# Vector-engine schedule of the top-MLP stages over the last interaction steps

A Trainium2 kernel in raw Bass, reviewed for correctness before it was run.

## The reference

~~~python
import numpy as np
import jax
import jax.numpy as jnp
def _softmax(x, axis=-1):
    return jax.nn.softmax(x, axis=axis)
def _gelu(x):
    return jax.nn.gelu(x, approximate=True)
def _silu(x):
    return jax.nn.silu(x)
def _sigmoid(x):
    return jax.nn.sigmoid(x)
def _layernorm(x, axis=-1, eps=1e-05):
    m = jnp.mean(x, axis=axis, keepdims=True)
    v = jnp.var(x, axis=axis, keepdims=True)
    return (x - m) / jnp.sqrt(v + eps)
def _scatter_add(tgt, idx, src, axis=0):
    return tgt.at[idx].add(src)
def _segment_sum(src, seg, n):
    return jax.ops.segment_sum(src, seg, n)
kernel_name = 'mk_dlrm_tower_d1_rec_r8_cfe735'
def setup_inputs(seed: int=0):
    np.random.seed(seed)
    _w = jnp.asarray
    def _rec_inputs():
        import jax
        import jax.numpy as jnp
        _tk = jax.random.key(seed)
        dense_ctx = jax.random.normal(jax.random.fold_in(_tk, 190), (512, 16), jnp.float32)
        ids = jnp.stack([jax.random.randint(jax.random.fold_in(_tk, 200 + f), (512,), 0, v, jnp.int32) for f, v in enumerate([1250, 125000, 12500, 12500, 12500, 125000, 125000, 12500, 1000, 1250, 1250, 125000, 1250, 1000, 1000, 12500, 125000, 1250, 12500, 125000, 1000, 125000, 1250, 1250, 125000, 1250, 12500, 125000, 125000, 1250, 125000, 12500, 125000, 125000, 1250, 125000, 1000, 1000, 12500, 12500, 12500, 12500, 1000, 1250, 1000, 1250, 1000, 1250, 1000, 12500])], axis=1)
        tbl_0 = 0.05 * jax.random.normal(jax.random.fold_in(_tk, 500 + 0), (1250, 16), jnp.float32)
        tbl_1 = 0.05 * jax.random.normal(jax.random.fold_in(_tk, 500 + 1), (125000, 16), jnp.float32)
        tbl_2 = 0.05 * jax.random.normal(jax.random.fold_in(_tk, 500 + 2), (12500, 16), jnp.float32)
        tbl_3 = 0.05 * jax.random.normal(jax.random.fold_in(_tk, 500 + 3), (12500, 16), jnp.float32)
        tbl_4 = 0.05 * jax.random.normal(jax.random.fold_in(_tk, 500 + 4), (12500, 16), jnp.float32)
        tbl_5 = 0.05 * jax.random.normal(jax.random.fold_in(_tk, 500 + 5), (125000, 16), jnp.float32)
        tbl_6 = 0.05 * jax.random.normal(jax.random.fold_in(_tk, 500 + 6), (125000, 16), jnp.float32)
        tbl_7 = 0.05 * jax.random.normal(jax.random.fold_in(_tk, 500 + 7), (12500, 16), jnp.float32)
        tbl_8 = 0.05 * jax.random.normal(jax.random.fold_in(_tk, 500 + 8), (1000, 16), jnp.float32)
        tbl_9 = 0.05 * jax.random.normal(jax.random.fold_in(_tk, 500 + 9), (1250, 16), jnp.float32)
        tbl_10 = 0.05 * jax.random.normal(jax.random.fold_in(_tk, 500 + 10), (1250, 16), jnp.float32)
        tbl_11 = 0.05 * jax.random.normal(jax.random.fold_in(_tk, 500 + 11), (125000, 16), jnp.float32)
        tbl_12 = 0.05 * jax.random.normal(jax.random.fold_in(_tk, 500 + 12), (1250, 16), jnp.float32)
        tbl_13 = 0.05 * jax.random.normal(jax.random.fold_in(_tk, 500 + 13), (1000, 16), jnp.float32)
        tbl_14 = 0.05 * jax.random.normal(jax.random.fold_in(_tk, 500 + 14), (1000, 16), jnp.float32)
        tbl_15 = 0.05 * jax.random.normal(jax.random.fold_in(_tk, 500 + 15), (12500, 16), jnp.float32)
        tbl_16 = 0.05 * jax.random.normal(jax.random.fold_in(_tk, 500 + 16), (125000, 16), jnp.float32)
        tbl_17 = 0.05 * jax.random.normal(jax.random.fold_in(_tk, 500 + 17), (1250, 16), jnp.float32)
        tbl_18 = 0.05 * jax.random.normal(jax.random.fold_in(_tk, 500 + 18), (12500, 16), jnp.float32)
        tbl_19 = 0.05 * jax.random.normal(jax.random.fold_in(_tk, 500 + 19), (125000, 16), jnp.float32)
        tbl_20 = 0.05 * jax.random.normal(jax.random.fold_in(_tk, 500 + 20), (1000, 16), jnp.float32)
        tbl_21 = 0.05 * jax.random.normal(jax.random.fold_in(_tk, 500 + 21), (125000, 16), jnp.float32)
        tbl_22 = 0.05 * jax.random.normal(jax.random.fold_in(_tk, 500 + 22), (1250, 16), jnp.float32)
        tbl_23 = 0.05 * jax.random.normal(jax.random.fold_in(_tk, 500 + 23), (1250, 16), jnp.float32)
        tbl_24 = 0.05 * jax.random.normal(jax.random.fold_in(_tk, 500 + 24), (125000, 16), jnp.float32)
        tbl_25 = 0.05 * jax.random.normal(jax.random.fold_in(_tk, 500 + 25), (1250, 16), jnp.float32)
        tbl_26 = 0.05 * jax.random.normal(jax.random.fold_in(_tk, 500 + 26), (12500, 16), jnp.float32)
        tbl_27 = 0.05 * jax.random.normal(jax.random.fold_in(_tk, 500 + 27), (125000, 16), jnp.float32)
        tbl_28 = 0.05 * jax.random.normal(jax.random.fold_in(_tk, 500 + 28), (125000, 16), jnp.float32)
        tbl_29 = 0.05 * jax.random.normal(jax.random.fold_in(_tk, 500 + 29), (1250, 16), jnp.float32)
        tbl_30 = 0.05 * jax.random.normal(jax.random.fold_in(_tk, 500 + 30), (125000, 16), jnp.float32)
        tbl_31 = 0.05 * jax.random.normal(jax.random.fold_in(_tk, 500 + 31), (12500, 16), jnp.float32)
        tbl_32 = 0.05 * jax.random.normal(jax.random.fold_in(_tk, 500 + 32), (125000, 16), jnp.float32)
        tbl_33 = 0.05 * jax.random.normal(jax.random.fold_in(_tk, 500 + 33), (125000, 16), jnp.float32)
        tbl_34 = 0.05 * jax.random.normal(jax.random.fold_in(_tk, 500 + 34), (1250, 16), jnp.float32)
        tbl_35 = 0.05 * jax.random.normal(jax.random.fold_in(_tk, 500 + 35), (125000, 16), jnp.float32)
        tbl_36 = 0.05 * jax.random.normal(jax.random.fold_in(_tk, 500 + 36), (1000, 16), jnp.float32)
        tbl_37 = 0.05 * jax.random.normal(jax.random.fold_in(_tk, 500 + 37), (1000, 16), jnp.float32)
        tbl_38 = 0.05 * jax.random.normal(jax.random.fold_in(_tk, 500 + 38), (12500, 16), jnp.float32)
        tbl_39 = 0.05 * jax.random.normal(jax.random.fold_in(_tk, 500 + 39), (12500, 16), jnp.float32)
        tbl_40 = 0.05 * jax.random.normal(jax.random.fold_in(_tk, 500 + 40), (12500, 16), jnp.float32)
        tbl_41 = 0.05 * jax.random.normal(jax.random.fold_in(_tk, 500 + 41), (12500, 16), jnp.float32)
        tbl_42 = 0.05 * jax.random.normal(jax.random.fold_in(_tk, 500 + 42), (1000, 16), jnp.float32)
        tbl_43 = 0.05 * jax.random.normal(jax.random.fold_in(_tk, 500 + 43), (1250, 16), jnp.float32)
        tbl_44 = 0.05 * jax.random.normal(jax.random.fold_in(_tk, 500 + 44), (1000, 16), jnp.float32)
        tbl_45 = 0.05 * jax.random.normal(jax.random.fold_in(_tk, 500 + 45), (1250, 16), jnp.float32)
        tbl_46 = 0.05 * jax.random.normal(jax.random.fold_in(_tk, 500 + 46), (1000, 16), jnp.float32)
        tbl_47 = 0.05 * jax.random.normal(jax.random.fold_in(_tk, 500 + 47), (1250, 16), jnp.float32)
        tbl_48 = 0.05 * jax.random.normal(jax.random.fold_in(_tk, 500 + 48), (1000, 16), jnp.float32)
        tbl_49 = 0.05 * jax.random.normal(jax.random.fold_in(_tk, 500 + 49), (12500, 16), jnp.float32)
        _rk = jax.random.fold_in(_tk, 7)
        W_top1 = 0.0283866 * jax.random.normal(jax.random.fold_in(_tk, 801), (1241, 512), jnp.float32)
        W_top2 = 0.0441942 * jax.random.normal(jax.random.fold_in(_tk, 802), (512, 256), jnp.float32)
        W_top3 = 0.0625 * jax.random.normal(jax.random.fold_in(_tk, 803), (256, 1), jnp.float32)
        b_top1 = jnp.zeros((512,), jnp.float32)
        b_top2 = jnp.zeros((256,), jnp.float32)
        return (dense_ctx, ids, tbl_0, tbl_1, tbl_2, tbl_3, tbl_4, tbl_5, tbl_6, tbl_7, tbl_8, tbl_9, tbl_10, tbl_11, tbl_12, tbl_13, tbl_14, tbl_15, tbl_16, tbl_17, tbl_18, tbl_19, tbl_20, tbl_21, tbl_22, tbl_23, tbl_24, tbl_25, tbl_26, tbl_27, tbl_28, tbl_29, tbl_30, tbl_31, tbl_32, tbl_33, tbl_34, tbl_35, tbl_36, tbl_37, tbl_38, tbl_39, tbl_40, tbl_41, tbl_42, tbl_43, tbl_44, tbl_45, tbl_46, tbl_47, tbl_48, tbl_49, W_top1, b_top1, W_top2, b_top2, W_top3)
    dense_ctx, ids, tbl_0, tbl_1, tbl_2, tbl_3, tbl_4, tbl_5, tbl_6, tbl_7, tbl_8, tbl_9, tbl_10, tbl_11, tbl_12, tbl_13, tbl_14, tbl_15, tbl_16, tbl_17, tbl_18, tbl_19, tbl_20, tbl_21, tbl_22, tbl_23, tbl_24, tbl_25, tbl_26, tbl_27, tbl_28, tbl_29, tbl_30, tbl_31, tbl_32, tbl_33, tbl_34, tbl_35, tbl_36, tbl_37, tbl_38, tbl_39, tbl_40, tbl_41, tbl_42, tbl_43, tbl_44, tbl_45, tbl_46, tbl_47, tbl_48, tbl_49, W_top1, b_top1, W_top2, b_top2, W_top3 = _rec_inputs()
    def _L0_rec_setup():
        import jax, jax.numpy as jnp
        import numpy as np
        _NUM_FIELDS = 50
        _I_IDX, _J_IDX = np.triu_indices(_NUM_FIELDS, k=1)
        key = jax.random.key(seed)
        x = jax.random.normal(key, (2048, _NUM_FIELDS, 16), dtype=jnp.float32)
        return {'x': x}
    _L0_rec_all = _L0_rec_setup()
    _L0_rec_in = {k: v for k, v in _L0_rec_all.items() if k in ()}
    del _L0_rec_all
    return {'dense_ctx': dense_ctx, 'ids': ids, 'tbl_0': tbl_0, 'tbl_1': tbl_1, 'tbl_2': tbl_2, 'tbl_3': tbl_3, 'tbl_4': tbl_4, 'tbl_5': tbl_5, 'tbl_6': tbl_6, 'tbl_7': tbl_7, 'tbl_8': tbl_8, 'tbl_9': tbl_9, 'tbl_10': tbl_10, 'tbl_11': tbl_11, 'tbl_12': tbl_12, 'tbl_13': tbl_13, 'tbl_14': tbl_14, 'tbl_15': tbl_15, 'tbl_16': tbl_16, 'tbl_17': tbl_17, 'tbl_18': tbl_18, 'tbl_19': tbl_19, 'tbl_20': tbl_20, 'tbl_21': tbl_21, 'tbl_22': tbl_22, 'tbl_23': tbl_23, 'tbl_24': tbl_24, 'tbl_25': tbl_25, 'tbl_26': tbl_26, 'tbl_27': tbl_27, 'tbl_28': tbl_28, 'tbl_29': tbl_29, 'tbl_30': tbl_30, 'tbl_31': tbl_31, 'tbl_32': tbl_32, 'tbl_33': tbl_33, 'tbl_34': tbl_34, 'tbl_35': tbl_35, 'tbl_36': tbl_36, 'tbl_37': tbl_37, 'tbl_38': tbl_38, 'tbl_39': tbl_39, 'tbl_40': tbl_40, 'tbl_41': tbl_41, 'tbl_42': tbl_42, 'tbl_43': tbl_43, 'tbl_44': tbl_44, 'tbl_45': tbl_45, 'tbl_46': tbl_46, 'tbl_47': tbl_47, 'tbl_48': tbl_48, 'tbl_49': tbl_49, 'W_top1': W_top1, 'b_top1': b_top1, 'W_top2': W_top2, 'b_top2': b_top2, 'W_top3': W_top3}
def reference(dense_ctx, ids, tbl_0, tbl_1, tbl_2, tbl_3, tbl_4, tbl_5, tbl_6, tbl_7, tbl_8, tbl_9, tbl_10, tbl_11, tbl_12, tbl_13, tbl_14, tbl_15, tbl_16, tbl_17, tbl_18, tbl_19, tbl_20, tbl_21, tbl_22, tbl_23, tbl_24, tbl_25, tbl_26, tbl_27, tbl_28, tbl_29, tbl_30, tbl_31, tbl_32, tbl_33, tbl_34, tbl_35, tbl_36, tbl_37, tbl_38, tbl_39, tbl_40, tbl_41, tbl_42, tbl_43, tbl_44, tbl_45, tbl_46, tbl_47, tbl_48, tbl_49, W_top1, b_top1, W_top2, b_top2, W_top3):
    import jax
    import jax.numpy as jnp
    def _L0_rec_ref(x):
        import jax, jax.numpy as jnp
        import numpy as np
        _NUM_FIELDS = 50
        _I_IDX, _J_IDX = np.triu_indices(_NUM_FIELDS, k=1)
        gram = jnp.einsum('bid,bjd->bij', x, x)
        return gram[:, _I_IDX, _J_IDX]
    e = jnp.stack([tbl_0[ids[:, 0]], tbl_1[ids[:, 1]], tbl_2[ids[:, 2]], tbl_3[ids[:, 3]], tbl_4[ids[:, 4]], tbl_5[ids[:, 5]], tbl_6[ids[:, 6]], tbl_7[ids[:, 7]], tbl_8[ids[:, 8]], tbl_9[ids[:, 9]], tbl_10[ids[:, 10]], tbl_11[ids[:, 11]], tbl_12[ids[:, 12]], tbl_13[ids[:, 13]], tbl_14[ids[:, 14]], tbl_15[ids[:, 15]], tbl_16[ids[:, 16]], tbl_17[ids[:, 17]], tbl_18[ids[:, 18]], tbl_19[ids[:, 19]], tbl_20[ids[:, 20]], tbl_21[ids[:, 21]], tbl_22[ids[:, 22]], tbl_23[ids[:, 23]], tbl_24[ids[:, 24]], tbl_25[ids[:, 25]], tbl_26[ids[:, 26]], tbl_27[ids[:, 27]], tbl_28[ids[:, 28]], tbl_29[ids[:, 29]], tbl_30[ids[:, 30]], tbl_31[ids[:, 31]], tbl_32[ids[:, 32]], tbl_33[ids[:, 33]], tbl_34[ids[:, 34]], tbl_35[ids[:, 35]], tbl_36[ids[:, 36]], tbl_37[ids[:, 37]], tbl_38[ids[:, 38]], tbl_39[ids[:, 39]], tbl_40[ids[:, 40]], tbl_41[ids[:, 41]], tbl_42[ids[:, 42]], tbl_43[ids[:, 43]], tbl_44[ids[:, 44]], tbl_45[ids[:, 45]], tbl_46[ids[:, 46]], tbl_47[ids[:, 47]], tbl_48[ids[:, 48]], tbl_49[ids[:, 49]]], axis=1)
    z = _L0_rec_ref(e)
    z = z.reshape(z.shape[0], -1)
    h = jnp.concatenate([z, dense_ctx], axis=1)
    h = jnp.maximum(h @ W_top1 + b_top1, 0.0)
    h = jnp.maximum(h @ W_top2 + b_top2, 0.0)
    y = h @ W_top3
    return y
_drawn_inputs = setup_inputs
def setup_inputs(seed=0):
    import zlib
    import numpy as np
    out = dict(_drawn_inputs(seed))
    spreads = {'b_top1': (0.0, 0.1), 'b_top2': (0.0, 0.1)}
    factors = {'tbl_0': 5.194,
     'tbl_1': 5.133,
     'tbl_2': 4.317,
     'tbl_3': 4.329,
     'tbl_4': 4.764,
     'tbl_5': 4.834,
     'tbl_6': 4.26,
     'tbl_7': 4.505,
     'tbl_8': 4.934,
     'tbl_9': 4.732,
     'tbl_10': 4.399,
     'tbl_11': 4.782,
     'tbl_12': 4.333,
     'tbl_13': 4.519,
     'tbl_14': 4.888,
     'tbl_15': 4.597,
     'tbl_16': 4.927,
     'tbl_17': 4.387,
     'tbl_18': 4.62,
     'tbl_19': 4.872,
     'tbl_20': 4.442,
     'tbl_21': 4.658,
     'tbl_22': 4.802,
     'tbl_23': 4.651,
     'tbl_24': 4.275,
     'tbl_25': 4.503,
     'tbl_26': 4.425,
     'tbl_27': 4.958,
     'tbl_28': 4.51,
     'tbl_29': 5.003,
     'tbl_30': 5.211,
     'tbl_31': 5.676,
     'tbl_32': 4.678,
     'tbl_33': 4.458,
     'tbl_34': 5.459,
     'tbl_35': 4.473,
     'tbl_36': 4.781,
     'tbl_37': 4.456,
     'tbl_38': 4.57,
     'tbl_39': 4.355,
     'tbl_40': 4.688,
     'tbl_41': 4.655,
     'tbl_42': 4.658,
     'tbl_43': 4.423,
     'tbl_44': 4.31,
     'tbl_45': 4.79,
     'tbl_46': 4.552,
     'tbl_47': 4.17,
     'tbl_48': 4.658,
     'tbl_49': 4.716}
    for name, (base, spread) in spreads.items():
        noise = np.random.default_rng([zlib.crc32(name.encode()), seed]).standard_normal(out[name].shape)
        drawn = base * np.exp(spread * noise) if base else spread * noise
        out[name] = jnp.asarray(drawn.astype(out[name].dtype))
    for name, factor in factors.items():
        out[name] = (out[name] * factor).astype(out[name].dtype)
    return out
~~~

## The kernel before

This version deadlocked:

~~~text
DeadlockException: Deadlock detected!
simulate(): machine quiescent with 10 timeline(s) still parked — deadlock:
  core 0 I-1384: parked on SemWait { wait: SyncWait { sync_type: semaphore, id: 142, ant_name: Some("turned"), wait_mode: sem_ge_imm, wait_value: Some(13), wait_reg: None }, receive_overhead_ns: 8 }
  core 0 I-1386: parked on DeviceAcquire { device: Engine { engine: Activation, component: WAIT_STAGE }, role: OTHER, parts: DeviceParts { mask: 65535, mode: 0 } }
  core 0 I-1387: parked on DeviceAcquire { device: Engine { engine: Activation, component: WAIT_STAGE }, role: OTHER, parts: DeviceParts { mask: 65535, mode: 0 } }
  core 0 I-1388: parked on DeviceAcquire { device: Engine { engine: Activation, component: WAIT_STAGE }, role: OTHER, parts: DeviceParts { mask: 65535, mode: 0 } }
  core 0 I-1389: parked on DeviceAcquire { device: Engine { engine: Activation, component: WAIT_STAGE }, role: OTHER, parts: DeviceParts { mask: 65535, mode: 0 } }
  core 0 I-1391: parked on DeviceAcquire { device: Engine { engine: Activation, component: WAIT_STAGE }, role: OTHER, parts: DeviceParts { mask: 65535, mode: 0 } }
  core 0 I-1640: parked on SemWait { wait: SyncWait { sync_type: semaphore, id: 144, ant_name: Some("xt_ready"), wait_mode: sem_ge_imm, wait_value: Some(15), wait_reg: None }, receive_overhead_ns: 11 }
[cut]
~~~

~~~python
import numpy as np
import concourse.bass as bass
from concourse import mybir
from contextlib import ExitStack
P = 128
FIELDS, DIM, BATCH = 50, 16, 512
GROUPS = P // DIM
LOWER = 5
LOCALS = BATCH // GROUPS
STEP = 4
STEPS = LOCALS // STEP
PER_STEP = STEP * GROUPS
GATHERED = 27
PICKED = FIELDS - GATHERED
LOW = 8
SHORT, LONG = 1000, 1250
SHORTS = 10
LONGS = PICKED - SHORTS
TABS = PICKED + LONGS
QUAD = 32
PER = 6
BATCHES = [range(g, min(g + PER, PICKED)) for g in range(0, PICKED, PER)]
LAST_ROWS = STEP * GATHERED
BLOCKS = -(-(STEPS - 1) * LAST_ROWS // P) + 1
BLOCK_OF = [-(-(k + 1) * LAST_ROWS // P) - 1 for k in range(STEPS - 1)] + [BLOCKS - 1]
AHEAD = 11
H1, H2 = 512, 256
MS = H1 // P
K1 = 13
SETS = {"A": (0, 13), "B": (13, 26), "C": (26, 39), "D": (39, 50)}
LEFT = list(range(0, 50)) + list(range(0, 13))
RIGHT = list(range(13, 50)) + list(range(26, 50))
RCOL = 64
BANDS = {"A": (0, LEFT[0:39]), "D": (39, LEFT[39:63]),
         "B": (RCOL, RIGHT[0:37]), "C": (RCOL + 37, RIGHT[37:61])}
NL, NR = len(LEFT), len(RIGHT)
COLS = 13
WL, WR = 24, 26
SPARE = 125
CHUNKS = [range(0, 4), range(4, 8), range(8, 11), range(11, 13), range(13, 14), range(14, 15), range(15, 16)]
TAB_PARTS = [slice(0, 9), slice(9, PICKED), slice(PICKED, TABS)]
def field_order(sizes):
    order = sorted(range(len(sizes)), key=lambda f: (-sizes[f], f))
    return order[:GATHERED] + sorted(order[GATHERED:], key=lambda f: (sizes[f], f))
def w1_rows(order):
    pair, n = {}, 0
    for i in range(FIELDS):
        for j in range(i + 1, FIELDS):
            pair[(i, j)] = n
            n += 1
    rows = np.full((P, K1), -1, np.int64)
    for name, (lo, hi) in SETS.items():
        first, members = BANDS[name]
        for c in range(hi - lo):
            for r, m in enumerate(members):
                a, b = order[m], order[lo + c]
                key = (min(a, b), max(a, b))
                if key in pair:
                    rows[first + r, c] = pair.pop(key)
    assert not pair
    for k in range(DIM + 1):
        rows[SPARE + k % 3, k // 3] = n + k
    return rows
C_ID, C_FOLD, C_MASK, C_Q, C_QB, C_H, C_ALL = 0, 128, 192, 200, 202, 204, 205
def constants():
    c = np.zeros((P, C_ALL), np.float32)
    p = np.arange(P)
    c[:, C_ID:C_ID + P] = np.eye(P)
    for odd in range(2):
        c[p, C_FOLD + QUAD * odd + DIM * odd + p % DIM] = 1
    c[p, C_MASK + p // DIM] = 1
    c[:, C_Q], c[:, C_Q + 1] = p, -p
    c[:, C_QB], c[:, C_QB + 1] = P + p % QUAD, -(P + p % QUAD)
    c[:, C_H] = p // DIM
    return c
def build(nc, table, idx, offs, picked_ids, tabs_in, const_in, rest_in, zrow_in, corner_in, w1_in, w2_in, b2_in,
          w3_in, scratch, out):
    fp32, f32r = mybir.dt.float32, mybir.dt.float32r
    i32, u8 = mybir.dt.int32, mybir.dt.uint8
    ALU, ACT, AX = mybir.AluOpType, mybir.ActivationFunctionType, mybir.AxisListType
    with ExitStack() as ctx:
        def sb(name, shape, dt=fp32):
            return ctx.enter_context(nc.sbuf_tensor(name, shape, dt))
        def ps(name, shape):
            return ctx.enter_context(nc.psum_tensor(name, shape, fp32))
        def sem(name):
            return ctx.enter_context(nc.semaphore(name))
        ids = sb("ids", [P, BLOCKS * GROUPS], i32)
        off = sb("off", [P, BLOCKS * GROUPS], i32)
        rows = sb("rows", [P, BLOCKS * GROUPS], i32)
        emb = sb("emb", [P, BLOCKS, GROUPS * DIM])
        const = sb("const", [P, C_ALL])
        NF = PICKED * BATCH // P
        pid = sb("pid", [P, NF], i32)
        qh32 = sb("qh32", [P, 2, NF], i32)
        qh8 = sb("qh8", [P, 2, NF], u8)
        QB = -(-LONGS // 4)
        qb = sb("qb", [P, QB, BATCH], u8)
        w1 = sb("w1", [P, K1, H1])
        qh = w1[:, :, :].rearrange("p k n -> p (k n)").bitcast(u8)[:, 0:2 * PICKED * BATCH]
        qh = qh.rearrange("p (a f b) -> p a f b", a=2, b=BATCH)
        hi = sb("hi", [P, TABS, P], f32r)
        lo = sb("lo", [P, TABS, P], f32r)
        NOH, NMK = 4, 2 * PER
        onehot = sb("onehot", [P, NOH, BATCH], f32r)
        onehot_b = sb("onehot_b", [P, 2, BATCH], f32r)
        apart = sb("apart", [P, 2, BATCH])
        masked = sb("masked", [P, NMK, BATCH])
        flat = sb("flat", [P, (BLOCKS - 1) * P])
        xt = sb("xt", [P, STEPS, STEP, P])
        NBD = 2
        bd = sb("bd", [P, NBD, GROUPS, STEP, FIELDS])
        z = sb("z", [P, K1, BATCH])
        w2 = sb("w2", [P, MS, H2])
        b2 = sb("b2", [P, H2])
        w3 = sb("w3", [P, H2])
        h1 = sb("h1", [P, H1])
        h1s = sb("h1s", [P, MS, 64])
        h1t = sb("h1t", [P, MS, P])
        h2 = sb("h2", [P, H2])
        h2w = sb("h2w", [P, H2])
        y = sb("y", [P, len(CHUNKS)])
        tabs = z[:, :, :].rearrange("p k b -> p (k b)")[:, 0:TABS * P].rearrange("p (g x) -> p g x", x=P)
        tr = ps("tr", [P, P])
        gram = ps("gram", [P, 2, STEP, 256])
        h1p = ps("h1p", [P, H1])
        h1tp = ps("h1tp", [P, MS, P])
        h2p = ps("h2p", [P, 512])
        pick = gram[:, :, :, :].rearrange("p a b n -> p (a b n)").rearrange("p (s n) -> p s n", n=BATCH)
        sums = [h1p[:, :], h1tp[:, :, :].rearrange("p m b -> p (m b)"), h2p[:, :], h1p[:, :]]
        ids_here, rows_ready = sem("ids_here"), sem("rows_ready")
        const_here, pid_here = sem("const_here"), sem("pid_here")
        tabs_here = [sem(f"tabs_here{i}") for i in range(3)]
        split, qh_ready, scratch_ready = sem("split"), sem("qh_ready"), sem("scratch_ready")
        qh_here = [sem(f"qh_here{i}") for i in range(len(BATCHES))]
        qb_here = sem("qb_here")
        hi_ready, lo_ready = sem("hi_ready"), sem("lo_ready")
        even_ready, odd_ready, onehot_b_ready = sem("even_ready"), sem("odd_ready"), sem("onehot_b_ready")
        apart_ready = sem("apart_ready")
        picked, masked_ready = sem("picked"), sem("masked_ready")
        summed, small_ready = sem("summed"), sem("small_ready")
        rest_here, w1_here, w2_here = sem("rest_here"), sem("w1_here"), sem("w2_here")
        gathered = [sem(f"gathered{j}") for j in range(BLOCKS)]
        turned, flat_ready, xt_ready = sem("turned"), sem("flat_ready"), sem("xt_ready")
        bd_low, bd_high, h1_added = sem("bd_low"), sem("bd_high"), sem("h1_added")
        gram_ready, z_d, z_c, z_a, z_b = [sem(n) for n in ("gram_ready", "z_d", "z_c", "z_a", "z_b")]
        h1_ready, h1_copied, h1_turned, h1t_ready = sem("h1_ready"), sem("h1_copied"), sem("h1_turned"), sem("h1t_ready")
        h2_ready, h2_biased, y_ready, stored = sem("h2_ready"), sem("h2_biased"), sem("y_ready"), sem("stored")
        block = ctx.enter_context(nc.Block())
        def samples(c):
            return len(CHUNKS[c]) * PER_STEP
        def gram_at(first, n, k, width, at, cols):
            v = gram[first:first + n, k % 2, :, 0:GROUPS * width]
            return v.rearrange("p b (o j) -> p b o j", j=width)[:, :, :, at:at + cols]
        def z_at(first, n, k, cols):
            v = z[first:first + n, 0:cols, k * PER_STEP:(k + 1) * PER_STEP]
            return v.rearrange("p c (b o) -> p b o c", o=GROUPS)
        @block.gpsimd
        def _(pool):
            pool.wait_ge(rows_ready, 1)
            for k in range(BLOCKS):
                for o in range(GROUPS):
                    n = k * GROUPS + o
                    pool.indirect_dma_start(
                        out=emb[:, k, o * DIM:(o + 1) * DIM], out_offset=None, in_=table[:, :],
                        in_offset=bass.IndirectOffsetOnAxis(ap=rows[:, n:n + 1], axis=0)).then_inc(gathered[k], 16)
        @block.sync
        def _(sp):
            sp.dma_start(ids[:, :], idx).then_inc(ids_here, 16)
            sp.dma_start(off[:, :], offs).then_inc(ids_here, 16)
            sp.wait_ge(qh_ready, 1)
            sp.dma_start(scratch.rearrange("a (p x) -> p a x", p=P), qh8[:, :, :]).then_inc(scratch_ready, 16)
            sp.wait_ge(scratch_ready, 16)
            fields = scratch.rearrange("a (f b) -> a f b", b=BATCH)
            for i, f in enumerate(BATCHES):
                f = slice(f[0], f[-1] + 1)
                sp.dma_start(qh[:, :, f, :], fields[:, f, :].partition_broadcast(P)).then_inc(qh_here[i], 16)
                if i < 2:
                    sp.dma_start(tabs[:, TAB_PARTS[i + 1], :], tabs_in[:, TAB_PARTS[i + 1], :]).then_inc(tabs_here[i + 1], 16)
                if i == 0:
                    for j in range(P // QUAD):
                        own = fields[0, SHORTS + j:PICKED:4, :]
                        sp.dma_start(qb[QUAD * j:QUAD * (j + 1), 0:own.shape[0], :],
                                     own.partition_broadcast(QUAD)).then_inc(qb_here, 16)
            sp.wait_ge(lo_ready, 3)
            sp.dma_start(z[SPARE:P, :, :], rest_in).then_inc(rest_here, 16)
            sp.dma_start(z[NL:NL + 1, :, :], zrow_in).then_inc(rest_here, 16)
            sp.dma_start(z[39:NL, 11:13, :], corner_in).then_inc(rest_here, 16)
            sp.dma_start(w2[:, :, :], w2_in).then_inc(w2_here, 16)
            sp.dma_start(b2[:, :], b2_in.partition_broadcast(P)).then_inc(w2_here, 16)
            sp.dma_start(w3[:, :], w3_in.partition_broadcast(P)).then_inc(w2_here, 16)
            sp.wait_ge(masked_ready, PICKED)
            for part in (slice(0, 4), slice(4, 8), slice(8, K1)):
                sp.dma_start(w1[:, part, :], w1_in[:, part, :]).then_inc(w1_here, 16)
            for c, steps in enumerate(CHUNKS):
                sp.wait_ge(y_ready, c + 1)
                at = steps[0] * PER_STEP
                sp.dma_start(out[at:at + samples(c), :], y[0:samples(c), c:c + 1]).then_inc(stored, 16)
            sp.wait_ge(stored, 16 * len(CHUNKS))
        @block.tensor
        def _(pe):
            def pick_rows(g):
                pe.wait_ge(odd_ready if g % 2 else even_ready, g // 2 + 1)
                pe.wait_ge(lo_ready, 1 if g < 9 else 2 if g < SHORTS else 3)
                if g >= 4:
                    pe.wait_ge(masked_ready, g - 3)
                terms = [(hi, g, onehot[:, g % NOH, :]), (lo, g, onehot[:, g % NOH, :])]
                if g >= SHORTS:
                    b = g - SHORTS
                    pe.wait_ge(onehot_b_ready, b // 4 + 1)
                    terms += [(hi, PICKED + b, onehot_b[:, b // 4 % 2, :]), (lo, PICKED + b, onehot_b[:, b // 4 % 2, :])]
                for i, (part, at, moving) in enumerate(terms):
                    mm = nc.tensor.matmul(pick[:, g % 4, :], part[:, at, :], moving,
                                          start=i == 0, stop=i == len(terms) - 1)
                mm.then_inc(picked, 1)
            def add_up(t):
                n = len(BATCHES[t])
                pe.wait_ge(masked_ready, BATCHES[t][-1] + 1)
                if t == 3:
                    pe.wait_ge(small_ready, 1)
                first = t % 2 * PER
                for odd in range(2):
                    for j in range(GROUPS // 2):
                        o = 2 * j + odd
                        mm = nc.tensor.matmul(
                            sums[t][QUAD * j:QUAD * (j + 1), 0:n * LOCALS],
                            const[:, C_FOLD + QUAD * odd:C_FOLD + QUAD * (odd + 1)],
                            masked[:, first:first + n, o * LOCALS:(o + 1) * LOCALS], start=odd == 0, stop=odd == 1)
                mm.then_inc(summed, 1)
            def top1(c, blocks):
                n = samples(c)
                at = CHUNKS[c][0] * PER_STEP
                if blocks[0] == 0:
                    pe.wait_ge(z_a, CHUNKS[c][-1] + 1)
                    pe.wait_ge(z_b, CHUNKS[c][-1] + 1)
                    if c:
                        pe.wait_ge(h1_copied, c)
                    else:
                        pe.wait_ge(w1_here, 48)
                        pe.wait_ge(rest_here, 48)
                ways = P // n
                for k in blocks:
                    w = k % ways
                    mm = nc.tensor.matmul(h1p[n * w:n * (w + 1), :], z[:, k, at:at + n], w1[:, k, :],
                                          start=k < ways, stop=k + ways >= K1)
                if blocks[-1] == K1 - 1:
                    mm.then_inc(h1_ready, 1)
            def turn(c):
                pe.wait_ge(h1_copied, c + 1)
                if c:
                    pe.wait_ge(h1t_ready, c)
                for m in range(MS):
                    mm = nc.tensor.transpose(h1tp[:, m, :], h1[:, m * P:(m + 1) * P], const[:, C_ID:C_ID + P])
                mm.then_inc(h1_turned, 1)
            def top2(c):
                n = samples(c)
                if c == 0:
                    pe.wait_ge(w2_here, 48)
                else:
                    pe.wait_ge(h2_biased, c)
                pe.wait_ge(h1t_ready, c + 1)
                for m in range(MS):
                    mm = nc.tensor.matmul(h2p[0:n, 0:H2], h1t[:, m, 0:n], w2[:, m, :], start=m == 0, stop=m == MS - 1)
                mm.then_inc(h2_ready, 1)
            def turn_step(k):
                j = BLOCK_OF[k]
                if k and j == BLOCK_OF[k - 1]:
                    return
                pe.wait_ge(gathered[j], 16 * GROUPS)
                if j:
                    pe.wait_ge(flat_ready, j)
                nc.tensor.transpose(tr[:, :], emb[:, j, :], const[:, C_ID:C_ID + P]).then_inc(turned, 1)
            def multiply(k):
                pe.wait_ge(bd_low, k + 1)
                pe.wait_ge(bd_high, k + 1)
                if k >= 2:
                    pe.wait_ge(z_a, k - 1)
                    pe.wait_ge(z_b, k - 1)
                for b in range(STEP):
                    nc.tensor.matmul(gram[0:NL, k % 2, b, 0:GROUPS * WL], xt[:, k, b, 0:NL],
                                     bd[:, k % NBD, :, b, FIELDS - WL:FIELDS], start=True, stop=True)
                    mm = nc.tensor.matmul(gram[RCOL:RCOL + NR, k % 2, b, 0:GROUPS * WR], xt[:, k, b, RCOL:RCOL + NR],
                                          bd[:, k % NBD, :, b, 0:WR], start=True, stop=True)
                mm.then_inc(gram_ready, 1)
            pe.wait_ge(const_here, 16)
            for g in range(PICKED):
                pick_rows(g)
                if g % PER == 1 and g > PER:
                    add_up(g // PER - 1)
            add_up(len(BATCHES) - 1)
            middle = {7: [(turn, 0)], 11: [(turn, 1)], 13: [(turn, 2), (top1, 3, range(K1))],
                      14: [(top1, 4, range(K1))], 15: [(top1, 5, range(K1))]}
            after = {4: [(top1, 0, range(0, 5))], 5: [(top1, 0, range(5, 9))], 6: [(top1, 0, range(9, K1))],
                     7: [(top2, 0)],
                     8: [(top1, 1, range(0, 5))], 9: [(top1, 1, range(5, 9))], 10: [(top1, 1, range(9, K1))],
                     11: [(top2, 1), (top1, 2, range(0, 5))], 12: [(top1, 2, range(5, K1))],
                     13: [(top2, 2), (turn, 3), (top2, 3)], 14: [(turn, 4), (top2, 4)],
                     15: [(turn, 5), (top1, 6, range(K1)), (top2, 5), (turn, 6), (top2, 6)]}
            turn_step(0)
            for k in range(STEPS):
                if k > AHEAD:
                    turn_step(k)
                elif k < AHEAD:
                    turn_step(k + 1)
                for stage, *what in middle.get(k, []):
                    stage(*what)
                multiply(k)
                for stage, *what in after.get(k, []):
                    stage(*what)
        @block.scalar
        def _(act):
            act.dma_start(pid[:, :], picked_ids).then_inc(pid_here, 16)
            act.dma_start(const[:, :], const_in).then_inc(const_here, 16)
            act.dma_start(tabs[:, TAB_PARTS[0], :], tabs_in[:, TAB_PARTS[0], :]).then_inc(tabs_here[0], 16)
            def tables(i):
                act.wait_ge(tabs_here[i], 16)
                nc.scalar.copy(hi[:, TAB_PARTS[i], :], tabs[:, TAB_PARTS[i], :]).then_inc(hi_ready, 1)
            made = []
            def one_hot(dst, q, minus, ready):
                n, i = dst.shape[0], len(made)
                if i >= 2:
                    act.wait_ge(*made[i - 2])
                nc.scalar.activation(apart[0:n, i % 2, :], q, ACT.Abs, bias=const[0:n, minus:minus + 1]).then_inc(apart_ready, 1)
                act.wait_ge(apart_ready, i + 1)
                nc.scalar.activation(dst, apart[0:n, i % 2, :], ACT.Relu, bias=1.0, scale=-1.0).then_inc(ready, 1)
                made.append((ready, 1 + sum(m[0] is ready for m in made)))
            def place_sums(t):
                act.wait_ge(summed, t + 1)
                n, at = len(BATCHES[t]), BATCHES[t][0]
                src = sums[t][:, 0:n * LOCALS].rearrange("p (f b) -> p b f", b=LOCALS)
                for to in (GATHERED, RCOL + GATHERED - 13, RCOL + 37 + GATHERED - 26):
                    dst = xt[:, :, :, to + at:to + at + n].rearrange("p k b f -> p (k b) f")
                    cp = nc.scalar.copy(dst, src)
                cp.then_inc(small_ready, 1)
            tables(0)
            act.wait_ge(const_here, 16)
            for g in range(0, PICKED, 2):
                if g % PER == 0:
                    act.wait_ge(qh_here[g // PER], 16)
                if g in (2, 4):
                    tables(g // 2)
                if g >= SHORTS and (g - SHORTS) % 4 == 0:
                    b = (g - SHORTS) // 4
                    if b == 0:
                        act.wait_ge(qb_here, 64)
                    if b >= 2:
                        act.wait_ge(picked, SHORTS + 4 * (b - 1))
                    n = QUAD * min(4, LONGS - 4 * b)
                    one_hot(onehot_b[0:n, b % 2, :], qb[0:n, b, :], C_QB + 1, onehot_b_ready)
                if g >= NOH:
                    act.wait_ge(picked, g - NOH + 1)
                one_hot(onehot[:, g % NOH, :], qh[:, 0, g, :], C_Q + 1, even_ready)
                if g % PER == 4 and g > PER:
                    place_sums(g // PER - 1)
            for t in range(len(BATCHES)):
                if PER * (t + 1) + 4 >= PICKED:
                    place_sums(t)
            def lay_out(k):
                j = BLOCK_OF[k]
                new = k == 0 or j > BLOCK_OF[k - 1]
                if new:
                    act.wait_ge(turned, j + 1)
                if j < BLOCKS - 1:
                    if new:
                        nc.scalar.copy(flat[:, j * P:(j + 1) * P], tr[:, :]).then_inc(flat_ready, 1)
                    act.wait_ge(flat_ready, j + 1)
                    src = flat[:, k * LAST_ROWS:(k + 1) * LAST_ROWS]
                else:
                    src = tr[:, 0:LAST_ROWS]
                src = src.rearrange("p (b f) -> p b f", f=GATHERED)
                for at, n, to in ((0, GATHERED, 0), (0, 13, 50), (13, GATHERED - 13, RCOL), (26, GATHERED - 26, RCOL + 37)):
                    cp = nc.scalar.copy(xt[:, k, :, to:to + n], src[:, :, at:at + n])
                cp.then_inc(xt_ready, 1)
                if k >= NBD:
                    act.wait_ge(gram_ready, k - NBD + 1)
                act.wait_ge(xt_ready, k + 1)
                for o in range(LOWER, GROUPS):
                    cp = nc.scalar.mul(bd[:, k % NBD, o, :, :], xt[:, k, :, COLS:COLS + FIELDS],
                                       const[:, C_MASK + o:C_MASK + o + 1])
                cp.then_inc(bd_high, 1)
            def copy_h1(c):
                act.wait_ge(h1_ready, c + 1)
                if c:
                    act.wait_ge(h1_turned, c)
                nc.scalar.copy(h1[:, :], h1p[:, :]).then_inc(h1_copied, 1)
            middle = {13: 3, 14: 4, 15: 5}
            after = {6: 0, 10: 1, 12: 2, 15: 6}
            lay_out(0)
            for k in range(STEPS):
                if k > AHEAD:
                    lay_out(k)
                elif k < AHEAD:
                    lay_out(k + 1)
                if k in middle:
                    copy_h1(middle[k])
                act.wait_ge(gram_ready, k + 1)
                nc.scalar.copy(z_at(96, RCOL + NR - 96, k, COLS),
                               gram_at(96, RCOL + NR - 96, k, WR, COLS, COLS)).then_inc(z_c, 1)
                act.wait_ge(z_d, k + 1)
                nc.scalar.copy(z_at(0, 39, k, COLS), gram_at(0, 39, k, WL, 11, COLS)).then_inc(z_a, 1)
                if k in after:
                    copy_h1(after[k])
        @block.vector
        def _(dve):
            dve.wait_ge(ids_here, 32)
            nc.vector.tensor_tensor(rows[:, :], ids[:, :], off[:, :], ALU.add).then_inc(rows_ready, 1)
            dve.wait_ge(pid_here, 16)
            nc.vector.tensor_scalar(qh32[:, 0, :], pid[:, :], 3, None, ALU.logical_shift_right).then_inc(split, 1)
            nc.vector.tensor_scalar(qh32[:, 1, :], pid[:, :], LOW - 1, None, ALU.bitwise_and).then_inc(split, 1)
            dve.wait_ge(split, 2)
            nc.vector.tensor_copy(qh8[:, :, :], qh32[:, :, :]).then_inc(qh_ready, 1)
            def rest_of_tables(i):
                dve.wait_ge(hi_ready, i + 1)
                nc.vector.tensor_tensor(lo[:, TAB_PARTS[i], :], tabs[:, TAB_PARTS[i], :],
                                        hi[:, TAB_PARTS[i], :].bitcast(fp32), ALU.subtract).then_inc(lo_ready, 1)
            rest_of_tables(0)
            dve.wait_ge(const_here, 16)
            def mask(g):
                dve.wait_ge(picked, g + 1)
                if g >= NMK:
                    dve.wait_ge(summed, g // PER - 1)
                nc.vector.scalar_tensor_tensor(out=masked[:, g % NMK, :], in0=qh[:, 1, g, :],
                                               scalar=const[:, C_H:C_H + 1], in1=pick[:, g % 4, :],
                                               op0=ALU.is_equal, op1=ALU.mult).then_inc(masked_ready, 1)
            for g in range(PICKED):
                if g % PER == 0:
                    dve.wait_ge(qh_here[g // PER], 16)
                if g % 2:
                    if g >= NOH:
                        dve.wait_ge(picked, g - NOH + 1)
                    nc.vector.tensor_scalar(onehot[:, g % NOH, :], qh[:, 0, g, :], const[:, C_Q:C_Q + 1], None,
                                            ALU.is_equal).then_inc(odd_ready, 1)
                if g >= 2:
                    mask(g - 2)
                if g in (3, 5):
                    rest_of_tables(g // 2)
            mask(PICKED - 2)
            mask(PICKED - 1)
            dve.wait_ge(small_ready, len(BATCHES))
            def spread(k):
                dve.wait_ge(xt_ready, k + 1)
                if k >= NBD:
                    dve.wait_ge(gram_ready, k - NBD + 1)
                shape = [P, LOWER, STEP, FIELDS]
                cols = xt[:, k, :, COLS:COLS + FIELDS].unsqueeze(1).to_broadcast(shape)
                own = const[:, C_MASK:C_MASK + LOWER].unsqueeze(2).unsqueeze(3).to_broadcast(shape)
                nc.vector.tensor_tensor(bd[:, k % NBD, 0:LOWER], cols, own, ALU.mult).then_inc(bd_low, 1)
            added = [0]
            def relu_h1(c):
                n = samples(c)
                dve.wait_ge(h1_turned, c + 1)
                if c:
                    dve.wait_ge(h2_ready, c)
                src = h1tp[:, :, 0:n]
                if n <= P // 2:
                    parts = h1tp[:, :, :].rearrange("p m (w n) -> p m n w", n=n)
                    src = h1s[:, :, 0:n]
                    nc.vector.tensor_reduce(src, parts, AX.X, ALU.add).then_inc(h1_added, 1)
                    added[0] += 1
                    dve.wait_ge(h1_added, added[0])
                nc.vector.tensor_scalar(h1t[:, :, 0:n], src, 0.0, None, ALU.max).then_inc(h1t_ready, 1)
            def last(c):
                n = samples(c)
                dve.wait_ge(h2_ready, c + 1)
                if c == 0:
                    dve.wait_ge(w2_here, 48)
                else:
                    dve.wait_ge(y_ready, c)
                nc.vector.tensor_tensor(h2[0:n, :], h2p[0:n, 0:H2], b2[0:n, :], ALU.add).then_inc(h2_biased, 1)
                dve.wait_ge(h2_biased, c + 1)
                nc.vector.scalar_tensor_tensor(out=h2w[0:n, :], in0=h2[0:n, :], scalar=0.0, in1=w3[0:n, :],
                                               op0=ALU.max, op1=ALU.mult, accum_out=y[0:n, c:c + 1]).then_inc(y_ready, 1)
            middle = {7: [(relu_h1, 0)], 8: [(last, 0)], 11: [(relu_h1, 1)], 12: [(last, 1)], 13: [(relu_h1, 2)],
                      14: [(last, 2), (last, 3)], 15: [(last, 4)]}
            after = {13: [(relu_h1, 3)], 14: [(relu_h1, 4)], 15: [(relu_h1, 5), (last, 5), (relu_h1, 6), (last, 6)]}
            spread(0)
            for k in range(STEPS):
                if k > AHEAD:
                    spread(k)
                elif k < AHEAD:
                    spread(k + 1)
                for stage, c in middle.get(k, []):
                    stage(c)
                dve.wait_ge(gram_ready, k + 1)
                nc.vector.tensor_copy(z_at(QUAD, NL - QUAD, k, 11), gram_at(QUAD, NL - QUAD, k, WL, 0, 11)).then_inc(z_d, 1)
                dve.wait_ge(z_c, k + 1)
                nc.vector.tensor_copy(z_at(RCOL, 37, k, COLS), gram_at(RCOL, 37, k, WR, 0, COLS)).then_inc(z_b, 1)
                for stage, c in after.get(k, []):
                    stage(c)
def kernel(**inputs):
    import concourse.bacc as bacc
    from concourse.bass_utils import run_bass_kernel_spmd as run
    nc = bacc.Bacc("TRN2", target_bir_lowering=False, num_devices=1)
    tables = [np.asarray(inputs[f"tbl_{f}"]) for f in range(FIELDS)]
    sizes = [t.shape[0] for t in tables]
    order = field_order(sizes)
    assert [sizes[f] for f in order[GATHERED:]] == [SHORT] * SHORTS + [LONG] * LONGS
    ids = np.asarray(inputs["ids"])
    mine = ids.reshape(LOCALS, GROUPS, FIELDS)[..., order[:GATHERED]].transpose(0, 2, 1).reshape(-1, GROUPS)
    starts = np.cumsum([0] + [sizes[f] for f in order[:GATHERED - 1]]).astype(np.int32)
    begin = np.tile(starts, LOCALS)
    idx = np.zeros((BLOCKS * P, GROUPS), np.int32)
    offs = np.zeros((BLOCKS * P, GROUPS), np.int32)
    for at, rows in ((0, slice(0, -LAST_ROWS)), ((BLOCKS - 1) * P, slice(-LAST_ROWS, None))):
        n = len(begin[rows])
        idx[at:at + n] = mine[rows]
        offs[at:at + n] = begin[rows, None]
    idx, offs = (np.ascontiguousarray(a.reshape(BLOCKS, P, GROUPS).transpose(1, 0, 2)).reshape(P, -1) for a in (idx, offs))
    picked_ids = np.ascontiguousarray(
        ids.reshape(LOCALS, GROUPS, FIELDS)[..., order[GATHERED:]].transpose(2, 1, 0)).reshape(P, -1)
    tabs = np.zeros((P, TABS, LOW * DIM), np.float32)
    for g, f in enumerate(order[GATHERED:]):
        wide = np.zeros((2 * P * LOW, DIM), np.float32)
        wide[:sizes[f]] = tables[f]
        wide = wide.reshape(2, P, LOW * DIM)
        tabs[:, g] = wide[0]
        if g >= SHORTS:
            b = g - SHORTS
            tabs[QUAD * (b % 4):QUAD * (b % 4 + 1), PICKED + b] = wide[1, :QUAD]
    dense = np.asarray(inputs["dense_ctx"])
    rest = np.zeros((3, K1, BATCH), np.float32)
    for k in range(DIM):
        rest[k % 3, k // 3] = dense[:, k]
    rest[DIM % 3, DIM // 3] = 1.0
    w = np.concatenate([np.asarray(inputs["W_top1"]), np.asarray(inputs["b_top1"])[None], np.zeros((1, H1), np.float32)])
    arrays = {
        "table": np.concatenate([tables[f] for f in order[:GATHERED]], axis=0),
        "idx": idx,
        "offs": offs,
        "picked_ids": picked_ids,
        "tabs": tabs,
        "const": constants(),
        "rest": rest,
        "zrow": np.zeros((1, K1, BATCH), np.float32),
        "corner": np.zeros((NL - 39, 2, BATCH), np.float32),
        "w1": np.ascontiguousarray(w[w1_rows(order)]),
        "w2": np.ascontiguousarray(np.asarray(inputs["W_top2"]).reshape(MS, P, H2).transpose(1, 0, 2)),
        "b2": np.asarray(inputs["b_top2"]),
        "w3": np.ascontiguousarray(np.asarray(inputs["W_top3"]).reshape(-1)),
    }
    aps = [nc.dram_tensor("in_" + n, a.shape, mybir.dt.from_np(a.dtype), kind="ExternalInput").ap()
           for n, a in arrays.items()]
    scratch = nc.dram_tensor("scratch", (2, PICKED * BATCH), mybir.dt.uint8, kind="Internal").ap()
    out = nc.dram_tensor("out", (BATCH, 1), mybir.dt.float32, kind="ExternalOutput").ap()
    build(nc, *aps, scratch, out)
    r = run(nc, [{"in_" + n: a for n, a in arrays.items()}], core_ids=[0])
    return r.results[0]["out"]
~~~

## The change

The kernel runs a DLRM tower in raw Bass. It looks up 50 embeddings, forms pairwise dot products in 16 steps, and pushes seven sample chunks through a three-layer MLP whose stages are slotted between the steps. This change rearranges the Vector engine's stage tables so that the final bias, relu and dot product of chunk 2 run at the end of step 13, straight after chunk 3's relu. That frees `h2p` for chunk 3's second layer before the Vector engine or the PE turns to step 14.

~~~diff
--- before.py
+++ after.py
@@ -470,10 +470,10 @@
                 dve.wait_ge(h2_biased, c + 1)
                 nc.vector.scalar_tensor_tensor(out=h2w[0:n, :], in0=h2[0:n, :], scalar=0.0, in1=w3[0:n, :],
                                                op0=ALU.max, op1=ALU.mult, accum_out=y[0:n, c:c + 1]).then_inc(y_ready, 1)
             middle = {7: [(relu_h1, 0)], 8: [(last, 0)], 11: [(relu_h1, 1)], 12: [(last, 1)], 13: [(relu_h1, 2)],
-                      14: [(last, 2), (last, 3)], 15: [(last, 4)]}
-            after = {13: [(relu_h1, 3)], 14: [(relu_h1, 4)], 15: [(relu_h1, 5), (last, 5), (relu_h1, 6), (last, 6)]}
+                      14: [(last, 3)], 15: [(last, 4)]}
+            after = {13: [(relu_h1, 3), (last, 2)], 14: [(relu_h1, 4)], 15: [(relu_h1, 5), (last, 5), (relu_h1, 6), (last, 6)]}
             spread(0)
             for k in range(STEPS):
                 if k > AHEAD:
                     spread(k)
~~~

## The check

The check is the build for the chip, then a run in the instruction-level simulator with its race detector on. The run must end, and the outputs must be finite and agree with the reference within bounds. The ways it can end:

A. it passes
B. a data race: two accesses to the same memory (SBUF, PSUM or DRAM) that nothing orders, a PSUM bank conflict among them
C. a semaphore race: a wait that different increments can meet, or an increment or clear that is not ordered with a wait and can change what the wait sees
D. deadlock or hang: instructions wait on each other for ever, whether the build finds the cycle, the simulator stops, or the run times out
E. NaN or inf turns up in an output or on the way
F. wrong values: finite, but they differ from the reference by more than the check allows
G. a read of memory that was never written or still holds another tile's data, or an access out of bounds
H. the build refuses the kernel: no space, an operand or instruction that the hardware rules do not allow, or a check of the builder such as low-precision accumulation
I. the chip stops the program with an error

## The review, before the run

The old hang can be read from the code. At the end of step 13 the PE ran `top2(3)`, which waits `h2_biased >= 3`. Only `last(2)` raises that count to 3, and it stood behind `spread(14)`. That stage waits `xt_ready >= 15`, so it waits on `lay_out(14)`, which waits `turned >= 13`. The transpose behind that count came after `top2(3)` on the PE. The parked `turned` 13 and `xt_ready` 15 agree with this cycle.

**Step 13 now.**
- PE order is `turn_step(13)`, `turn(2)`, `top1(3)`, `multiply(13)`, `top2(2)`, `turn(3)`, `top2(3)`.
- `turn(2)` needs `h1_copied` 3, from ACT's `after[12]`. `top1(3)` needs `z_a` and `z_b` 13, from step 12.
- ACT copies h1 for chunk 3 before it waits on `gram_ready` 14, so `h1_copied` reaches 4.
- DVE runs `relu_h1(2)` before the gram copies, so `top2(2)` finds `h1t_ready` 3 and `h2_biased` 2.
- `relu_h1(3)` needs `h1_turned` 4 and `h2_ready` 3. `turn(3)` and `top2(2)` supply both before the PE blocks.
- `last(2)` needs `h2_ready` 3 and `y_ready` 2, both met. `top2(3)` then finds `h1t_ready` 4 and `h2_biased` 3.

**Step 14.** `turn_step(14)` needs `flat_ready` 12, from `lay_out(13)`. `last(3)` needs `h2_ready` 4, already issued in `after[13]`. `top1(4)`, `copy_h1(4)`, `turn(4)`, `relu_h1(4)` and `top2(4)` chain through `h1_copied` 5, `h1_turned` 5, `h1t_ready` 5 and `h2_biased` 4.

**Step 15.** `turn_step(15)` needs `flat_ready` 13. `last(4)` needs `h2_ready` 5. The tail alternates `relu_h1(5)`, `last(5)`, `relu_h1(6)`, `last(6)` against `turn(5)`, `top1(6)`, `top2(5)`, `turn(6)`, `top2(6)`. `top2(5)` needs `h2_biased` 5 and `top2(6)` needs 6. ACT supplies `h1_copied` 6 and 7. No cycle remains.

**Counts.** `last` still runs for chunks 0 to 6 in order, so `y_ready` and `h2_biased` each reach 7 and the output loop gets all its counts. Each of these semaphores is raised by one engine only. `turned` totals 14, because steps 6 and 12 share blocks 5 and 10 with their predecessors.

**Buffers touched.**
- `h2p`: `pe.wait_ge(h2_biased, c)` orders the next write after the bias read. Safe.
- `h2`, `h2w`: `dve.wait_ge(y_ready, c)` orders reuse. Each `y` column, when written, is separate from the columns the earlier output DMAs read.
- `h1t`: `dve.wait_ge(h2_ready, c)` keeps the PE's read ahead of the overwrite.
- `h1tp` and `h1s`: `turn(c)` waits `h1t_ready >= c`, so the earlier DVE reads are complete.
- `h1` and `h1p`: guarded by `h1_turned` and `h1_copied` in the two directions.

**PSUM banks.** `z_c` reads quadrant 3 while `z_d` reads quadrant 1. `z_a` waits for `z_d` and `z_b` waits for `z_c`, after which quadrants 0–1 and 2–3 are apart. The Trainium skill's "PSUM — Partial Sum Buffer" page allows different quadrants of one bank at the same time. `multiply` waits for `z_a` and `z_b` of step k-2 before reuse.

**Split accumulation.** With n=64 or 32, `h1p[n * w:n * (w + 1), :]` lands on whole quadrants, and each way has its own `start`. The `tensor_reduce` over w precedes the relu. For n=96, partitions 96–127 hold chunk 1's finite values, and their transposed columns are not used.

**Uninitialised reads and aliases.** z rows 0–62, 63, 64–124 and 125–127 are all filled, with `corner` covering rows 39–62 of columns 11–12. The tabs/z and qh/w1 aliases wait on `lo_ready` 3 and `masked_ready` 23. SBUF use is near 205 KiB, unchanged by this edit.

**Least trusted place.** The PE/ACT/DVE handshakes of the last two steps deserve the least trust, because the old run stopped before step 14's gram and nothing there has been exercised. Worked through with numbers, they close.

Chances: A 0.89, B 0.03, C 0.01, D 0.03, E 0.005, F 0.025, G 0.005, H 0.003, I 0.002.
Forecast: A

## The result

The version passed the check.

## Why

The earlier run decides where the fault was. Before the change, the Vector engine had `(last, 2)` in its step 14 table, behind `spread(14)`. The PE had `(top2, 3)` at the end of step 13, ahead of `turn_step(14)`.

- `top2(3)` waited `pe.wait_ge(h2_biased, c)` with c = 3. Only `last(2)` lifts that count to 3.
- `last(2)` stood behind `spread(14)`, which waits `dve.wait_ge(xt_ready, k + 1)`, that is 15.
- `xt_ready` 15 comes from `lay_out(14)`, which waits `act.wait_ge(turned, j + 1)`. `BLOCK_OF[14]` is 12, so the value is 13.
- `turned` 13 comes from `turn_step(14)`, behind `top2(3)` in PE order.

The parked waits on `turned` 13 and `xt_ready` 15 are two links of that ring.

The change moves one link. `after = {13: [(relu_h1, 3), (last, 2)], ...` puts `last(2)` in step 13, before `spread(14)`. It needs `h2_ready` 3, from `top2(2)`, and `y_ready` 2, from `last(1)` in step 12. Both precede `top2(3)`. `relu_h1(3)`, just ahead of it, needs `h1_turned` 4 and `h2_ready` 3. The PE issues `top2(2)` and `turn(3)` before `top2(3)`, so neither wait reaches forward.

**Step 14.** `last(3)` stands behind `spread(14)`, but its count, `h2_biased` 4, is first wanted on another engine by `top2(4)`. The PE reaches that only after `turn_step(14)` and `multiply(14)`.

**Step 15.** `last(4)` stands behind `spread(15)`, and `h2_biased` 5 is first wanted on another engine by `top2(5)`, after `turn_step(15)`. So every bias count taken behind a `spread` is now wanted by the PE only after the transpose which that `spread` needs.

**Order of the last stages.** They still run for chunks 0 to 6 in order. `dve.wait_ge(y_ready, c)` and `dve.wait_ge(h2_biased, c + 1)` both take the count as the chunk number. With `last(3)` ahead of `last(2)`, the engine would already park on `h2_ready` 4, since `top2(3)` waits for `h2_biased` 3 from the later `last(2)`; the wait for `y_ready` 3 behind it also needs that later stage (not run).

**A slip of the same kind.** Moving `(last, 3)` into the step 15 table would place it behind `spread(15)`. `top2(4)`, at the end of PE step 14, waits for `h2_biased` 4 and stands before `turn_step(15)`. That rebuilds the ring one step later (not run).

**Shared buffers.** From chunk 1 on, `h2p` is rewritten only after `pe.wait_ge(h2_biased, c)`. `h1t` is rewritten only after `dve.wait_ge(h2_ready, c)`. The move changes no wait and carries `last(2)` only past `spread(14)`, with which it shares no buffer, so the data are ordered as before. The passing run, with its race detector, covers steps 14 and 15, which the earlier run did not finish.

**Not settled.** One passing run is shown. No timing is shown, so nothing says what the move costs or gains. The parked list is cut, so the PE wait on `h2_biased` is derived from the code and not read from the message.

## On a chip

Nothing shown is a chip run. The gram copies let two engines read one PSUM bank in different quadrants, which the Trainium skill's "PSUM — Partial Sum Buffer" page reports as clean on trn2. Its "VectorE: DVE Perf Modes" page names a trn2 bug in which dense semaphore increments from one engine can deadlock another; whether the simulator models it is not shown.

## The review in hindsight

The forecast of A was right. The step that decided it was rebuilding the old ring from the code, checking it against the two parked waits, then showing that the moved stage depends on nothing later: "`last(2)` needs `h2_ready` 3 and `y_ready` 2, both met. `top2(3)` then finds `h1t_ready` 4 and `h2_biased` 3." It then carried the same counts through steps 14 and 15, where the earlier run gave no evidence.

One place is thinner than its conclusion. For step 15 the review says "`last(4)` needs `h2_ready` 5" and moves on. It does not remark that `last(4)` sits behind `spread(15)` exactly as `last(2)` once sat behind `spread(14)`. What makes it harmless is that `top2(5)` comes after `turn_step(15)` in PE order. The waits it lists imply this, but the comparison with the old fault is left to the reader.

## What to carry to other kernels

When each engine has its own table of stages per step, a wait count is safe only if the stage that raises it does not stand behind something the waiting engine must still issue. After repairing one such ring, look for the same shape in the neighbouring steps: list each stage placed behind a step's first wait, and check that its count is wanted only after the instruction which that first wait needs. Where counts stand for chunk numbers, also check that a moved stage still runs in chunk order.
